# A change to a kernel

A Trainium2 kernel in raw Bass. Each change is traced through the code before it is run; then its result is given, and at the end why.

## The inputs

From the reference program:

~~~python
kernel_name = 'mk_seq_preln_d2_jaxref_r8_21b268'
~~~

The reference program's inputs, by name, type and shape:

~~~text
L0_attn_token_embeddings: float32 [8, 512, 128]
L0_attn_splat_positions: float32 [64, 128]
L0_attn_splat_log_scales: float32 [64]
L0_attn_splat_amplitudes: float32 [64]
L0_attn_Wv: float32 [128, 128]
L0_attn_Wo: float32 [128, 128]
L0_ffn_weight: float32 [128, 128]
L0_ffn_ln_gamma: float32 [128]
L0_ffn_ln_beta: float32 [128]
L1_attn_Wqa: float32 [128, 64]
L1_attn_Wqb: float32 [64, 128]
L1_attn_Wkva: float32 [128, 32]
L1_attn_Wkvb: float32 [32, 64]
L1_attn_Wout: float32 [128, 128]
L1_attn_bout: float32 [128]
L1_ffn_w_router: float32 [16, 128]
L1_ffn_gate_up_proj: float32 [16, 128, 512]
L1_ffn_down_proj: float32 [16, 256, 128]
L1_ffn_w_gate: float32 [256, 128]
L1_ffn_w_up: float32 [256, 128]
L1_ffn_w_down: float32 [128, 256]
~~~

## The kernel

This version passes the check below. Parts that the changes do not touch are left out, as marked.

~~~python
from contextlib import ExitStack
import numpy as np
import concourse.bass as bass
from concourse import mybir
F32, BF16 = mybir.dt.float32, mybir.dt.bfloat16
I32, U32 = mybir.dt.int32, mybir.dt.uint32
ALU = mybir.AluOpType
ACT = mybir.ActivationFunctionType
AX = mybir.AxisListType.X
REDUCE_ADD, REDUCE_MAX = bass.bass_isa.ReduceOp.add, bass.bass_isa.ReduceOp.max
P = 128
B, T = 8, 512
TILES = T // P
NSPLAT = 64
H, KVH, HD = 16, 4, 8
GRP = H // KVH
QC, KC = H * HD, KVH * HD
RC = QC + KC
NE, FE = 16, 256
# ... lines 20 to 23 left out
ROW = 2 * P + 1
# ... lines 25 to 37 left out
HALF = P // 2
SHIFT_ROW = 48
# ... lines 40 to 45 left out
PLAN = {(0, 1): [('SPLITA', 1)],
# ... lines 47 to 65 left out
 (3, 4): [('DOWN', -1), ('CT', 1)]}
DVE_STEPS = {'AVT': [('AVT', 0)],
 'DOWN': [('DOWN', 3)],
# ... lines 69 to 94 left out
SCATTER_AT = {(0, 2): 0, (0, 5): 1, (0, 8): 2, (1, 1): 3}
AV_AT = {9: [(0, 0)], 1: [(1, 1), (1, 3)], 3: [(1, 2)]}
AV_COPY_AT, CLIP_AT, VALUES_AT = 3, (0, 6), (0, 4)
PRE_PIECES = ("Y", "T2", "QKV0", "QKV1", "SPLITA", "SPLITB", "CT", "UP0", "UP1")
CT_OF = {0: 1, 1: 2, 2: 3, 3: 0}
def plan(prev, nxt):
    out, n = {}, {"pre": 0, "post": 0}
    for kv in range(KVH):
        for u in range(UNITS):
            for name, off in PLAN.get((kv, u), ()):
                if (off < 0 and not prev) or (off > 0 and not nxt):
                    continue
                bank = "pre" if name in PRE_PIECES else "post"
                out.setdefault((kv, u), []).append((name, off, n[bank]))
                n[bank] += 1
    return out, n
def steps_of(order, steps):
    out = {}
    for (kv, u), pieces in order.items():
        for name, off, n in pieces:
            for step, delay in steps.get(name, ()):
                out.setdefault(divmod(kv * UNITS + u + delay, UNITS), []).append((step, name, off, n))
    return out
PRE_USES, POST_USES = plan(True, True)[1]["pre"], plan(True, True)[1]["post"]
HEAD = [("Y", 0), ("T2", 0), ("QKV0", 0), ("QKV1", 0), ("Y", 1), ("SPLITA", 0), ("SPLITB", 0),
        ("T2", 1), ("QKV0", 1), ("QKV1", 1)]
HEAD_MAX = {("T2", 1): range(0, 4), ("QKV0", 1): range(4, UNITS)}
SELECT_AT = {("SPLITB", 0): 0, ("T2", 1): 1, ("QKV0", 1): 2, ("QKV1", 1): 3}
HEAD_USES = len(HEAD) + 1
# ... lines 124 to 130 stand in the diff
    return b // 2 + b % 2
def rows_copied(item):
    kv, i = divmod(item, 3)
    if kv == 0:
        return (1, None, 2)[i]
    return 4 * kv - 2 + (1, 3, 4)[i]
def pre_use(b, n):
    return HEAD_USES + (n if isinstance(b, int) and b == 0 else FIRST_PRE + PRE_USES * (b - 1) + n)
def post_use(b, n):
    return n if isinstance(b, int) and b == 0 else FIRST_POST + POST_USES * (b - 1) + n
def tail_use(name):
    same = [x for x in TAIL if (x in PRE_PIECES) == (name in PRE_PIECES)]
    first = pre_use(B - 1, plan(True, False)[1]["pre"]) if name in PRE_PIECES else post_use(B, 0) + 1
    return first + same.index(name)
def bank_uses(name, b, kv=None):
    if isinstance(b, int) and (name, b) in HEAD:
        return HEAD.index((name, b)) + 1
    if name == "CT" and kv == 0 and isinstance(b, int) and b == 0:
        return HEAD_USES
    if name in TAIL and isinstance(b, int) and b == B - 1:
        return tail_use(name) + 1
    off = {0: 1, None: None}.get(kv, 0) if name == "CT" else next(o for v in PLAN.values() for p, o in v if p == name)
    body = b - off
    order, _ = plan(not isinstance(body, int) or body > 0, not isinstance(body, int) or body < B - 1)
    n = next(n for (slot, u), v in order.items() for p, o, n in v if p == name and (kv is None or CT_OF[slot] == kv))
    return (pre_use if name in PRE_PIECES else post_use)(body, n) + 1
def max_bank(b, kv, u):
    return (UNITS * (KVH * b + kv) + u) % MAX_BANKS
def last_units(b, kv, u):
    return UNITS * (kv - 2) + u if b == B - 1 and kv >= 2 else None
# ... lines 161 to 184 left out
def build(nc, ins, out):
    ctx = ExitStack()
    with ctx:
# ... lines 188 to 196 left out
        xres = sb("xres", [P, B + 1, TILES, P])
# ... lines 198 to 204 left out
        two = range(2)
# ... lines 206 to 210 left out
        before = sb("before", [P, P], BF16)
# ... lines 212 to 233 left out
        down_t = sb("down_t", [P, 2, P])
# ... lines 235 to 274 left out
        av_sb = [output_tile([P, T]) for i in two]
        rden = sb("rden", [P, TILES, 2 * GRP])
        o_tok = [output_tile([P, TILES, P]) for i in two]
        o_t = output_tile([P, T])
        st3, mv3, rs3 = sb("st3", [P, TILES, 6]), sb("mv3", [P, TILES, 2]), sb("rs3", [P, 4, TILES])
        xn3, xt3 = sb("xn3", [P, TILES, P]), sb("xt3", [P, T])
        lmax, score = sb("lmax", [P, TILES]), sb("score", [P, 2, TILES])
        top, pri = sb("top", [P, TILES, NE]), sb("pri", [P, TILES])
        onehot = sb("onehot", [P, TILES + 1, NE], BF16)
        place, place_s = sb("place", [P, TILES, NE]), sb("place_s", [P, TILES])
        place_i = [sb(f"place_i{i}", [P, TILES], U32) for i in two]
        th, sg = sb("th", [P, T]), sb("sg", [P, T])
        hid = sb("hid", [P, 2, T])
        rows = [sb(f"rows{i}", [P, TILES, ROW]) for i in two]
        pad_rows = sb("pad_rows", [P, ROW])
        cnt, cnt_i, ntile_i = sb("cnt", [P, NE]), sb("cnt_i", [P, NE], I32), sb("ntile_i", [P, NE], I32)
        ntile, ends = sb("ntile", [P, NE]), sb("ends", [P, NE])
        slot_no = sb("slot_no", [P, 1])
        ended, s_tmp = sb("ended", [P, NE]), sb("s_tmp", [P, NE])
        s_val = sb("s_val", [P, 6])
        s_tab, s_row = sb("s_tab", [P, 2]), sb("s_row", [2, P], I32)
        base_i = sb("base_i", [1, NE], I32)
        slot = [expert_tile([P, ROW]) for i in range(OUT_R)]
        d_xt = [expert_tile([P, P]) for i in two]
        d_th = [expert_tile([P, FE]) for i in two]
        d_h = [expert_tile([P, FE]) for i in two]
        d_ht = [expert_tile([P, FE]) for i in two]
        d_out = [expert_tile([P, P]) for i in range(OUT_R)]
        last_th, last_sg = w_ring[0:2], w_ring[2:4]
        bank = [ctx.enter_context(nc.psum_tensor(f"bank{i}", [P, T], F32)) for i in range(8)]
        MAXB, SCB, AVB, PREB, POSTB = bank[0:3], bank[3:5], bank[5], bank[6], bank[7]
        SELB = bank[3:6] + bank[7:8]
        XTB, D2B, EGB, OB, ZTB = bank[0:2], bank[2], bank[3], bank[4:6], bank[6:8]
        GT_AT = TILES * NSPLAT
        M_AT = GT_AT + NSPLAT
        names = """w_p w_small w_ffn w_attn w_moe w_rope w_experts
            const_pool const_dve ident_ready s_dve s_act s_pe1 s_copy1 s_pe2 s_copy2 beta_part wq_ready
            x_loaded0 x_loaded1 x_loaded2 x_loaded3
            a_stats a_rstd a_mid a_xn a_xt_ps a_xt a_d2_ps a_d2 a_e_ps a_e a_gt_ps a_gt a_et a_m_ps a_m a_o_ps a_den a_x1
            a_stats2 a_rstd2 a_zn a_zt_ps a_zt a_zmax zlim_part zlim_row zlim_one zlim_all zlim
            pre_full pre_free post_full post_free
            zclip x2 arg2 arg3 a_arg a_arg2 xbias rstd2 centred2 xn2_ready rope_mul v_ready rope_add part_hi rest_lo part_mid part_lo
            sel_zero sel_ready first_ps first_rows first_keys parts_stored0 parts_stored1 parts_loaded0 parts_loaded1
# ... lines 318 to 324 stand in the diff
        block = ctx.enter_context(nc.Block())
        @block.sync
        def _(sp):
            load = lambda dst, src, sm: sp.dma_start(dst, src).then_inc(s[sm], 16)
            for q in lanes:
                load(xres[:, q], x_d[q], f"x_loaded{q}")
            load(w_in["p"][:], ins["p"], "w_p")
            with nc.allow_non_contiguous_dma(reason="columns of one value for each partition"):
                load(logs[:], ins["logs"].rearrange("(p a) -> p a", a=1), "w_small")
                load(amp[:], ins["amp"].rearrange("(p a) -> p a", a=1), "w_small")
                load(gamma_c[:], ins["gamma"].rearrange("(p a) -> p a", a=1), "w_small")
                load(beta_c[:], ins["beta"].rearrange("(p a) -> p a", a=1), "w_small")
            for n in ("wv", "wo"):
                load(w_in[n][:], ins[n], "w_attn")
            load(w_in["wffn"][:], ins["wffn"], "w_ffn")
            for n in ("wqa", "wqb", "wkva", "wkvb"):
                load(w_in[n][:], ins[n], "w_attn")
            load(w_in["bout"][:], ins["bout"].rearrange("(a f) -> a f", a=1), "w_attn")
            load(w_in["router"][:], ins["router"], "w_moe")
            load(w_in["wg"][:], ins["wg"].rearrange("(c p) f -> p c f", p=P), "w_moe")
            load(w_in["wu"][:], ins["wu"].rearrange("(c p) f -> p c f", p=P), "w_moe")
            load(w_in["wd"][:], ins["wd"], "w_moe")
            for q in lanes:
                sp.wait_ge(s[f"x_loaded{q}"], 16)
                load(xres[:, LANES + q], x_d[LANES + q], f"x_loaded{q}")
            load(rope_c[:], ins["rope_c"], "w_rope")
            load(rope_s[:], ins["rope_s"], "w_rope")
            wout_rows = ins["wout"].rearrange("(a e c d) f -> a c e d f", a=2, e=2, d=HD)
            for pair in two:
# ... lines 354 to 357 left out
            sp.wait_ge(s["pad_ready"], 1)
            sp.dma_start(rows_d[NE * CAP:NE * CAP + P, :], pad_rows[:]).then_inc(s["pads_sent"], 16)
            sp.wait_ge(s["const_pool"], 20)
            def parts_to_rows(b, par, past):
                sp.wait_ge(s["pre_free"], bank_uses("SPLITB", b))
# ... lines 363 to 376 left out
            def shift_to_rows(b, par, kv, groups):
                g = kv % 2
                sp.wait_ge(s["pre_free"], bank_uses("CT", b, kv))
# ... lines 380 to 401 left out
            sp.wait_ge(s["table"], 1)
            for e in range(PADS_SP):
                end = sp.value_load(base_i[0:1, e:e + 1], min_val=0, max_val=NE * CAP)
                sp.dma_start(rows_d[bass.ds(end, P), :], pad_rows[:]).then_inc(s["pads_sent"], 16)
            for i in two:
                sp.wait_ge(s[f"rows_sent{i}"], 16 * TILES * B // 2)
            sp.wait_ge(s["pads_sent"], 16 * (NE + 1))
            sp.wait_ge(s["table_ready"], 1)
# ... lines 410 to 424 left out
        def _(pool):
# ... lines 426 to 459 left out
            def centre1(b):
                if b >= 3:
                    pool.wait_ge(s["a_gt_ps"], b - 2)
                g.tensor_tensor(a_xn[b % 3][:], xres[:, b], wide(f_rs[:, b, 2]), ALU.add).then_inc(s["a_mid"], 1)
# ... lines 464 to 478 left out
            def res(b):
                return xres[:, b] if isinstance(b, int) else xres[:, bass.ds(b, 1)].rearrange("p a j f -> p (a j) f")
            def norm2(b):
                pool.wait_ge(s["arg2"], 2 * b + 2)
                root(rs2[:, 1], rs2[:, 0], "rstd2")
                g.tensor_tensor(xn2[:], res(b), wide(rs2[:, 2]), ALU.add).then_inc(s["centred2"], 1)
# ... lines 485 to 487 left out
            def norm3(b):
# ... lines 489 to 492 left out
                g.tensor_tensor(xn3[:], res(b), wide(rs3[:, 2]), ALU.add).then_inc(s["centred3"], 1)
# ... lines 494 to 496 left out
            def expert_in(b, par, past):
                pool.wait_ge(s["xn3_ready"], b + 1)
                pool.wait_ge(s["route"], 5 * b + 5)
                pool.wait_ge(s[f"rows_sent{par}"], 16 * TILES * past)
                g.tensor_tensor(rows[par][:, :, 0:P], xn3[:], wide(score[:, 1]), ALU.mult).then_inc(s["expert_in"], 1)
            def values(b, par, n):
                pool.wait_ge(s["pre_free"], n)
                if not isinstance(b, int) or b >= 2:
                    pool.wait_ge(s["av_ps"], 4 * KVH * (b - 1))
                for e in two:
                    dst = vv[par][:].rearrange("p j (a e) c -> p (j a) e c", e=2)[:, :, e, 16 * e:16 * e + HD]
                    g.tensor_copy(dst, v_next[:].rearrange("p j (a e d) -> p (j a) e d", e=2, d=HD)[:, :, e]).then_inc(s["v_ready"], 1)
            def xbias(b):
                pool.wait_ge(s["centred2"], b + 1)
                xb = res(b)
                g.tensor_tensor(xb, xb, bout_rows[:].unsqueeze(1).to_broadcast([P, TILES, P]), ALU.add)\
                 .then_inc(s["xbias"], 1)
            def add(b, hf):
                if not isinstance(b, int) or 2 * b + hf:
                    pool.wait_ge(s["rest_lo"], 2 * b + hf)
                pool.wait_ge(s["rope_mul"], 6 * b + 3 * hf + 3)
                g.tensor_tensor(rot[:], rot_c[:], rot_s[:], ALU.add).then_inc(s["rope_add"], 1)
            def part_rest(b, hf):
                if not isinstance(b, int) or 2 * b + hf:
                    pool.wait_ge(s["part_lo"], 2 * b + hf)
                pool.wait_ge(s["part_hi"], 2 * b + hf + 1)
                g.tensor_tensor(rest[:], rot[:], parts[:, 2 * hf:2 * hf + 2, :, 0], ALU.subtract).then_inc(s["rest_lo"], 1)
            def part_low(b, hf):
                pool.wait_ge(s["part_mid"], 2 * b + hf + 1)
# ... lines 526 to 533 stand in the diff
                    g.tensor_tensor(idle_pool[:, 0:1], idle_pool[:, 1:2], idle_pool[:, 1:2], ALU.add)
                g.indirect_dma_start(rows_d, bass.IndirectOffsetOnAxis(place_i[par][:, j:j + 1], 0), rows[par][:, j, :],
                                     None, bounds_check=NE * CAP - 1, oob_is_err=False)\
                 .then_inc(s[f"rows_sent{par}"], 16)
            for b in two:
                norm2(b)
                xbias(b)
                for hf in two:
                    add(b, hf)
                    part_rest(b, hf)
                    part_low(b, hf)
                if b == 0:
                    values(0, 0, HEAD.index(("QKV1", 0)) + 1)
            def body(b, par, past, prev=True, nxt=True):
                steps = steps_of(plan(prev, nxt)[0], POOL_STEPS)
                before_prev = past + par - 1 if not isinstance(past, int) or prev else 0
                for kv in range(KVH):
                    for u in range(UNITS):
                        if (kv, u) in SCATTER_AT and b >= 2:
                            down_scatter(b - 2, par, SCATTER_AT[kv, u])
                        if (kv, u) == VALUES_AT and nxt:
                            values(b + 1, 1 - par, bank_uses("QKV1", b + 1))
                        for step, name, off, _ in steps.get((kv, u), ()):
                            if step == "NORM3":
                                norm3(b - 1)
                            elif step == "EXPERT_IN":
                                expert_in(b - 1, 1 - par, before_prev)
                            elif step == "NORM2":
                                norm2(b + 2)
                            elif step == "XBIAS":
                                xbias(b + 2)
                            else:
                                {"ADD": add, "REST": part_rest, "LOW": part_low}[step](b + 2, int(name[3]))
# ... lines 567 to 588 left out
        def _(act):
# ... lines 590 to 605 left out
            for dst, src in ((wvt[:], bank[0][:, 0:128]), (splat_t[:], bank[0][:, 128:192]),
                             (wqat[:], bank[0][0:64, 192:320]), (wkvat[:], bank[0][0:32, 320:448]),
                             (router_t[:], bank[0][:, 448:464]), (gate_t[:], bank[1][:, 0:256]),
                             (up_t[:], bank[1][:, 256:512]), (down_t[:], bank[2][:, 0:256].rearrange("p (c f) -> p c f", c=2))):
# ... lines 610 to 633 left out
            def centre_z(b):
# ... lines 635 to 637 left out
                for j in range(TILES):
                    a.activation(a_zn[b % 2][:, j], xres[:, b, j], ACT.Identity, bias=a_rs[:, b, 3, j:j + 1], scale=a_rs[:, b, 1, j:j + 1])\
# ... lines 640 to 647 left out
            def t2(b, n):
                act.wait_ge(s["pre_full"], n + 1)
                a.copy(xt2[:], PREB[:]).then_inc(s["pre_free"], 1)
            def high(b, hf):
                act.wait_ge(s["rope_add"], 2 * b + hf + 1)
                if hf == 0 and (not isinstance(b, int) or b > 0):
                    act.wait_ge(s["pre_full"], bank_uses("SPLITB", b - 1))
# ... lines 655 to 658 left out
            def split_a(b, n, par, past):
# ... lines 660 to 662 left out
                a.copy(qt[:, 0:2], PREB[:].bitcast(BF16).rearrange("p (c t) -> p c t", c=2)).then_inc(s["pre_free"], 1)
            def split_b(b, n):
                act.wait_ge(s["pre_full"], n + 1)
                both = PREB[:].bitcast(BF16)
                a.copy(qt[:, 2], both[:, 0:T])
                a.copy(kt[:], both[0:3 * KC, T:2 * T]).then_inc(s["pre_free"], 1)
            def ct(gb, kv, n, groups):
                act.wait_ge(s["pre_full"], n + 1)
                act.wait_ge(s[f"shift_loaded{kv % 2}"], 32 * groups)
                a.copy(shift_t[kv % 2][:], PREB[:].bitcast(BF16)[0:2 * GRP * TILES, 0:P]).then_inc(s["pre_free"], 1)
            def ot(b, n):
                act.wait_ge(s["post_full"], n + 1)
                a.copy(o_t[:], POSTB[:]).then_inc(s["post_free"], 1)
            def t3(b, n):
                act.wait_ge(s["post_full"], n + 1)
                a.copy(xt3[:], POSTB[:]).then_inc(s["post_free"], 1)
# ... lines 679 to 681 left out
            def gate(b, n, hf):
                act.wait_ge(s["post_full"], n + 1)
                a.activation(th[:], POSTB[:], ACT.Tanh, scale=0.5).then_inc(s["tanh_g"], 1)
            def av_copy(b, pair):
                act.wait_ge(s["av_ps"], 4 * (KVH * b + 2 * pair + 2))
                a.copy(av_sb[pair][:], AVB[:]).then_inc(s["av_copied"], 1)
# ... lines 688 to 758 left out
            for name in TAIL:
                n = tail_use(name)
# ... lines 761 to 766 left out
            for hf in two:
                act.wait_ge(s["last_inner"], 2 * hf + 1)
                a.activation(last_th[hf][:], bank[2 * hf][:], ACT.Tanh, scale=0.5).then_inc(s["tanh_g"], 1)
            act.wait_ge(s["table"], 1)
            for e in range(PADS_SP, NE):
                end = act.value_load(base_i[0:1, e:e + 1], min_val=0, max_val=NE * CAP)
                a.dma_start(rows_d[bass.ds(end, P), :], pad_rows[:]).then_inc(s["pads_sent"], 16)
# ... lines 774 to 800 left out
        def _(dve):
# ... lines 802 to 821 left out
            v.tensor_reduce(small_s(3), squares[:], AX, ALU.add).then_inc(s["s_dve"], 1)
# ... lines 823 to 827 left out
            v.tensor_reduce(small[:, 8:9], w_in["wffn"][:], AX, ALU.add, apply_absolute_value=True).then_inc(s["beta_part"], 1)
# ... lines 829 to 834 left out
            def res(b):
                if isinstance(b, int):
                    return lambda j: xres[:, b, j]
                return lambda j: xres[:, bass.ds(b, 1), j].rearrange("p a f -> p (a f)")
            def front(b):
# ... lines 840 to 842 left out
                v.tensor_scalar(f_rs[:, b, 0], f_mv[:, b, :, 1], LN_EPS, None, ALU.add).then_inc(s["a_arg"], 1)
                v.tensor_scalar(f_rs[:, b, 2], f_mv[:, b, :, 0], -1.0, None, ALU.mult).then_inc(s["a_arg"], 1)
            def tables():
                dve.wait_ge(s["s_copy2"], 5)
                v.tensor_scalar(small[:, 10:11], small[:, 9:10], 1.0 / (P * P), EPS_BETA, ALU.mult, ALU.add).then_inc(s["wq_ready"], 1)
# ... lines 848 to 859 left out
                v.memset(xres[:, B], 1.0).then_inc(s["const_dve"], 1)
# ... lines 861 to 866 left out
                v.tensor_copy(pad_rows[:, 2 * P:ROW].bitcast(I32), s_val[:, 1:2].bitcast(I32)).then_inc(s["pad_ready"], 1)
                dve.wait_ge(s["s_dve"], 10)
                v.tensor_copy(e_base[:], e_start[:]).then_inc(s["s_dve"], 1)
            def distance(b):
                dve.wait_ge(s["a_d2_ps"], b + 1)
                v.tensor_scalar(a_et[b % 3], D2B[0:NSPLAT, :], small_s(2), 0.0, ALU.add, ALU.min).then_inc(s["a_d2"], 1)
# ... lines 873 to 877 left out
            def attended(b, h):
# ... lines 879 to 881 left out
                v.tensor_scalar(den[:, 0, 2 * h:2 * h + 2], o[:, :, P], EPS_SPLAT, None, ALU.add).then_inc(s["a_den"], 1)
# ... lines 883 to 885 left out
                for j in two:
                    xb = res(b)(2 * h + j)
                    v.scalar_tensor_tensor(xb, o[:, j, 0:P], den[:, 1, 2 * h + j:2 * h + j + 1], xb, ALU.mult, ALU.add)\
                     .then_inc(s["a_x1"], 1)
            def stats_z(b):
# ... lines 891 to 893 left out
                v.tensor_scalar(a_rs[:, b, 0], a_mv[:, b, :, 1], 1.0 + FFN_LN_EPS, LN_EPS * FFN_LN_EPS, ALU.mult, ALU.add)\
# ... lines 895 to 930 left out
            def y(b, n):
                dve.wait_ge(s["pre_full"], n + 1)
                xb = xres[:, b] if isinstance(b, int) else xres[:, bass.ds(b, 1)].rearrange("p a j f -> p (a j) f")
                v.scalar_tensor_tensor(xb, PREB[:].rearrange("p (j f) -> p j f", j=TILES), small[:, 5:6], xb, ALU.mult, ALU.add)\
                 .then_inc(s["pre_free"], 1)
            def stats2(b, half):
                if half == 0:
                    dve.wait_ge(s["pre_free"], bank_uses("Y", b))
# ... lines 939 to 942 left out
                v.tensor_scalar(rs2[:, 0], mv2[:, :, 1], LN_EPS, None, ALU.add).then_inc(s["arg2"], 1)
                v.tensor_scalar(rs2[:, 2], mv2[:, :, 0], -1.0, None, ALU.mult).then_inc(s["arg2"], 1)
            def qkv(b, n, hf, part):
# ... lines 946 to 948 left out
                o = PREB[:, 0:2 * (RC + KC)].rearrange("p (j f) -> p j f", j=2)
# ... lines 950 to 985 left out
            def avt(b, par, pair, n):
                dve.wait_ge(s["post_full"], n + 1)
                o = POSTB[:].rearrange("p (j h c) -> p j h c", j=TILES, h=2 * GRP)
                v.reciprocal(rden[:], o[:, :, :, HD]).then_inc(s["o_rden"], 1)
                dve.wait_ge(s["o_rden"], 2 * b + pair + 1)
                v.tensor_tensor(o_tok[par][:, :, HALF * pair:HALF * (pair + 1)].rearrange("p j (h d) -> p j h d", h=2 * GRP),
                                o[:, :, :, 0:HD], rden[:].unsqueeze(3).to_broadcast([P, TILES, 2 * GRP, HD]), ALU.mult)\
                 .then_inc(s["post_free"], 1)
            def outp(b, n):
                dve.wait_ge(s["post_full"], n + 1)
                dve.wait_ge(s["xbias"], b + 1)
                xb = xres[:, b] if isinstance(b, int) else xres[:, bass.ds(b, 1)].rearrange("p a j f -> p (a j) f")
                v.tensor_tensor(xb, POSTB[:].rearrange("p (j f) -> p j f", j=TILES), xb, ALU.add).then_inc(s["post_free"], 1)
            def stats3(b, half):
                if half == 0:
                    dve.wait_ge(s["post_free"], bank_uses("OUTP", b))
# ... lines 1002 to 1005 left out
                v.tensor_scalar(rs3[:, 0], mv3[:, :, 1], LN_EPS, None, ALU.add).then_inc(s["arg3"], 1)
                v.tensor_scalar(rs3[:, 2], mv3[:, :, 0], -1.0, None, ALU.mult).then_inc(s["arg3"], 1)
            def router(b, n, part):
                lg = POSTB[:, 0:TILES * NE].rearrange("p (j e) -> p j e", j=TILES)
# ... lines 1010 to 1013 left out
                elif part == 1:
                    dve.wait_ge(s["route"], 5 * b + 1)
                    v.tensor_tensor(top[:], lg, wide(lmax[:]), ALU.is_ge).then_inc(s["post_free"], 1)
                elif part == 2:
                    dve.wait_ge(s["post_free"], n + 1)
# ... lines 1019 to 1026 left out
            def expert_in(b, par, past):
                dve.wait_ge(s["score_tanh"], b + 1)
                v.tensor_scalar(score[:, 1], score[:, 0], 0.5, 0.5, ALU.mult, ALU.add).then_inc(s["route"], 1)
                dve.wait_ge(s[f"rows_sent{par}"], 16 * TILES * past)
                num = token_no[:, b] if isinstance(b, int) else token_no[:, bass.ds(b, 1)].rearrange("p a j -> p (a j)")
                v.tensor_copy(rows[par][:, :, 2 * P].bitcast(I32), num).then_inc(s["numbered"], 1)
            def gate(b, n, hf):
                if hf:
                    dve.wait_ge(s["pre_free"], bank_uses("UP0", b))
                dve.wait_ge(s["tanh_g"], 2 * b + hf + 1)
                v.scalar_tensor_tensor(sg[:], th[:], 1.0, POSTB[:], ALU.add, ALU.mult).then_inc(s["post_free"], 1)
            def up(b, n, hf):
                dve.wait_ge(s["post_free"], bank_uses(f"GATE{hf}", b))
                dve.wait_ge(s["pre_full"], n + 1)
                v.tensor_tensor(hid[:, hf], sg[:], PREB[:], ALU.mult).then_inc(s["pre_free"], 1)
            def rank(b, par, n, part):
                if part == 0:
                    dve.wait_ge(s["post_full"], n + 1)
                    r = POSTB[:, 0:TILES * NE].rearrange("p (j e) -> p j e", j=TILES)
                    v.tensor_tensor(place[:], r, e_base[:].unsqueeze(1).to_broadcast([P, TILES, NE]), ALU.add)\
                     .then_inc(s["place_ready"], 1)
                elif part == 1:
                    dve.wait_ge(s["place_ready"], 4 * b + 1)
                    v.tensor_tensor(e_base[:], POSTB[:, TILES * NE:(TILES + 1) * NE], e_base[:], ALU.add)\
                     .then_inc(s["post_free"], 1)
                    v.tensor_tensor(place[:], place[:], onehot[:, 0:TILES], ALU.mult).then_inc(s["place_ready"], 1)
                elif part == 2:
                    dve.wait_ge(s["place_ready"], 4 * b + 2)
                    v.tensor_reduce(place_s[:], place[:], AX, ALU.add).then_inc(s["place_ready"], 1)
# ... lines 1056 to 1058 left out
            def carry(b, par, n):
                dve.wait_ge(s["post_full"], n + 1)
                xb = xres[:, b] if isinstance(b, int) else xres[:, bass.ds(b, 1)].rearrange("p a j f -> p (a j) f")
                v.scalar_tensor_tensor(rows[par][:, :, P:2 * P], POSTB[:].rearrange("p (j f) -> p j f", j=TILES), 0.5, xb,
                                       ALU.mult, ALU.add).then_inc(s["post_free"], 1)
# ... lines 1064 to 1083 left out
            def body(b, par, past, prev=True, nxt=True):
                steps = steps_of(plan(prev, nxt)[0], DVE_STEPS)
                before_prev = past + par - 1 if not isinstance(past, int) or prev else 0
                for kv in range(KVH):
                    for u in range(UNITS):
# ... lines 1089 to 1093 left out
                        for name, _, off, n in steps.get((kv, u), ()):
# ... lines 1095 to 1117 left out
                            elif name == "DOWN":
                                carry(b - 1, 1 - par, post)
# ... lines 1120 to 1127 left out
            for name in TAIL:
                n = tail_use(name)
                if name == "OUTP":
# ... lines 1131 to 1133 left out
                    dve.wait_ge(s["arg3"], 2 * B)
                    dve.wait_ge(s["rstd3"], B)
                    dve.wait_ge(s["expert_in"], B - 1)
                    for j in range(TILES):
                        last = v.tensor_scalar(xn3[:, j], xres[:, B - 1, j], rs3[:, 2, j:j + 1], rs3[:, 1, j:j + 1], ALU.add, ALU.mult)
                    last.then_inc(s["xn3_ready"], 1)
                elif name == "ROUTER":
                    for part in range(5):
                        router(B - 1, n, part)
                    expert_in(B - 1, 1, B // 2 - 1)
                elif name == "RANK":
                    rank(B - 1, 1, n, 0)
                    rank(B - 1, 1, n, 1)
                    dve.wait_ge(s["post_free"], n + 1)
                    v.tensor_copy(base_i[:], e_base[0:1, :]).then_inc(s["table"], 1)
                    rank(B - 1, 1, n, 2)
                    rank(B - 1, 1, n, 3)
            for hf in two:
                dve.wait_ge(s["tanh_g"], 2 * B - 1 + hf)
                v.scalar_tensor_tensor(last_sg[hf][:], last_th[hf][:], 1.0, bank[2 * hf][:], ALU.add, ALU.mult).then_inc(s["last_sg"], 1)
                dve.wait_ge(s["last_sg"], hf + 1)
                dve.wait_ge(s["last_inner"], 2 * hf + 2)
                v.tensor_tensor(hid[:, hf], last_sg[hf][:], bank[2 * hf + 1][:], ALU.mult).then_inc(s["last_hid"], 1)
            v.tensor_tensor(cnt[:], e_base[:], e_start[:], ALU.subtract).then_inc(s["table"], 1)
            dve.wait_ge(s["table"], 2)
            v.tensor_scalar(cnt_i[:], cnt[:], float(P - 1), None, ALU.add).then_inc(s["table"], 1)
            dve.wait_ge(s["table"], 3)
            v.tensor_scalar(ntile_i[:], cnt_i[:], P.bit_length() - 1, None, ALU.logical_shift_right).then_inc(s["table"], 1)
            dve.wait_ge(s["table"], 4)
# ... lines 1163 to 1180 stand in the diff
            dve.wait_ge(s["table"], 14)
            v.tensor_scalar(s_tab[:, 0:1], s_val[:, 4:5], float(NE * CAP), None, ALU.min).then_inc(s["table"], 1)
            dve.wait_ge(s["table_ps"], 1)
            v.tensor_copy(s_row[:], bank[4][0:2, 0:P]).then_inc(s["table_ready"], 1)
            def d_step(n, r):
                p = r % 2
                dve.wait_ge(s["d_tanh"], n + 1)
                v.scalar_tensor_tensor(d_th[p][:], d_th[p][:], 1.0, bank[2 + p][:, 0:FE], ALU.add, ALU.mult)\
                 .then_inc(s["d_sg"], 1)
                dve.wait_ge(s["d_sg"], n + 1)
                if not isinstance(n, int) or n >= 2:
                    dve.wait_ge(s["d_ht_ps"], n - 1)
                v.tensor_tensor(d_h[p][:], d_th[p][:], bank[2 + p][:, FE:2 * FE], ALU.mult).then_inc(s["d_hid"], 1)
            def d_output(n, r, past):
                dve.wait_ge(s["d_dn_ps"], n + 1)
                dve.wait_ge(s[f"out_sent{r}"], 16 * past)
                dve.wait_ge(s[f"slot_in{r}"], 16 * past + 16)
                v.scalar_tensor_tensor(d_out[r][:], bank[6 + r % 2][:, 0:P], 0.5, slot[r][:, P:2 * P], ALU.mult, ALU.add)\
                 .then_inc(s["d_out_ready"], 1)
            def d_slot(n, r, past):
                if not isinstance(n, int) or n + 1 < SLOTS:
                    d_step(n + 1, r + 1)
                if not isinstance(n, int) or n > 0:
                    back = (r - 1) % OUT_R
                    d_output(n - 1, back, past - (r == 0))
            d_step(0, 0)
            for n in range(OUT_R):
                d_slot(n, n, 0)
            for i in range(1, FULL):
# ... lines 1210 to 1215 left out
        def _(pe):
            t = nc.tensor
            mm = lambda o, l, r, start=True, stop=True: t.matmul(o, l, r, start=start, stop=stop)
# ... lines 1219 to 1235 left out
            mm(bank[3][:, 0:128], wvt[:], w_in["wo"][:]).then_inc(s["s_pe2"], 1)
            mm(bank[3][:, 128:256], wqat[:], w_in["wqb"][:]).then_inc(s["s_pe2"], 1)
            mm(bank[3][:, 256:288], wkvat[:], kv_cols[:, :, 0]).then_inc(s["s_pe2"], 1)
            mm(bank[3][:, 288:320], wkvat[:], kv_cols[:, :, 1]).then_inc(s["s_pe2"], 1)
            mm(bank[3][:, 320:384], ones[0:NSPLAT, :], diag_a[:]).then_inc(s["s_pe2"], 1)
            mm(bank[3][:, 384:512], ones[0:1, :], w_in["bout"][:]).then_inc(s["s_pe2"], 1)
            pe.wait_ge(s["beta_part"], 1)
            mm(bank[2][:, 256:257], ones[:], small[:, 8:9]).then_inc(s["s_pe2"], 1)
            pe.wait_ge(s["s_copy2"], 5)
            def keep_warm(n, at=0):
                for _ in range(n):
                    mm(bank[at][:], identb[:], zt[:, B, 0:2 * P].bitcast(BF16))
            def turn_tiles(dst, src, idn=None):
                for j in range(TILES):
                    last = t.transpose(dst[:, P * j:P * j + P], src(j), ident[:])
                return last
# ... lines 1252 to 1254 left out
            def distance(b):
# ... lines 1256 to 1258 left out
                mm(D2B[0:NSPLAT, :], splat_t[:], a_xt[b % 2][:], stop=False)
                pe.wait_ge(s["a_xt"], 2 * b + 2)
                mm(D2B[0:NSPLAT, :], a_rows[:], a_sq[b % 2][:], start=False).then_inc(s["a_d2_ps"], 1)
            def turn_e(b):
# ... lines 1263 to 1265 left out
                mm(EGB[:, 0:NSPLAT], a_et[b % 3][:, 0:P], ident[0:NSPLAT, 0:NSPLAT])
                for j in range(1, TILES):
                    last = t.transpose(EGB[:, NSPLAT * j:NSPLAT * j + NSPLAT], a_et[b % 3][:, P * j:P * j + P], ident[0:NSPLAT, 0:NSPLAT])
                last.then_inc(s["a_e_ps"], 1)
            def gather(b):
                pe.wait_ge(s["a_e"], b + 1)
                for j in range(TILES):
                    last = mm(EGB[:, GT_AT:M_AT], a_xn[b % 3][:, j], a_e[b % 2][:, j], j == 0, j == TILES - 1)
                last.then_inc(s["a_gt_ps"], 1)
            def mix(b):
                pe.wait_ge(s["a_gt"], b + 1)
                mm(EGB[0:NSPLAT, M_AT:M_AT + P], a_gt[b % 2][:], wvo[:]).then_inc(s["a_m_ps"], 1)
            def attend(b, h):
# ... lines 1279 to 1281 left out
                for j in two:
                    tile = 2 * h + j
                    last = mm(OB[h][:, (P + 1) * j:(P + 1) * (j + 1)], a_et[b % 3][:, P * tile:P * tile + P], a_m[b % 2][:])
                last.then_inc(s["a_o_ps"], 1)
# ... lines 1286 to 1312 left out
            mm(EGB[:, 0:1], ones[0:1, :], zlim[0:1, 1:2]).then_inc(s["zlim_all"], 1)
# ... lines 1314 to 1319 left out
            def post_bank(n):
                if not isinstance(n, int) or n > 0:
                    pe.wait_ge(s["post_free"], n)
            def y(b, n):
                pre_bank(n)
                pe.wait_ge(s["zclip"], b + 1)
                for j in range(TILES):
                    last = mm(PREB[:, P * j:P * j + P], zc[:, P * j:P * j + P], wq[:])
                last.then_inc(s["pre_full"], 1)
            def t2(b, n):
                pre_bank(n)
                pe.wait_ge(s["xn2_ready"], b + 1)
                turn_tiles(PREB, lambda j: xn2[:, j]).then_inc(s["pre_full"], 1)
            def qkv(b, n, hf):
                pre_bank(n)
                for j in two:
                    c = P * (2 * hf + j)
                    last = mm(PREB[:, (RC + KC) * j:(RC + KC) * (j + 1)], xt2[:, c:c + P], wqkv[:])
                last.then_inc(s["pre_full"], 1)
            def split_a(b, n):
                pre_bank(n)
                pe.wait_ge(s["part_lo"], 2 * b + 2)
                both = PREB[:].bitcast(BF16)
                for c in two:
                    for j in range(TILES):
                        last = t.transpose(both[:, T * c + P * j:T * c + P * j + P], parts[:, j, 0:QC, c], identb[:])
                last.then_inc(s["pre_full"], 1)
            def split_b(b, n):
                pre_bank(n)
                both = PREB[:].bitcast(BF16)
                for j in range(TILES):
                    t.transpose(both[:, P * j:P * j + P], parts[:, j, 0:QC, 2], identb[:])
                for j in range(TILES):
                    last = t.transpose(both[0:3 * KC, T + P * j:T + P * j + P], parts[:, j, QC:RC].rearrange("p k c -> p (k c)"), identb[:])
                last.then_inc(s["pre_full"], 1)
            def ct(gb, kv, n):
                pre_bank(n)
                pe.wait_ge(s["shift_split"], 2 * (KVH * gb + kv) + 2)
                t.transpose(PREB[:].bitcast(BF16)[0:2 * GRP * TILES, 0:P], shift[kv % 2][:].rearrange("p r c n -> p (r c n)"), identb[:])\
                 .then_inc(s["pre_full"], 1)
            def avt(b, pair, n):
                post_bank(n)
                pe.wait_ge(s["av_copied"], 2 * b + pair + 1)
                turn_tiles(POSTB, lambda j: av_sb[pair][:, P * j:P * j + P]).then_inc(s["post_full"], 1)
            def ot(b, par, n):
                post_bank(n)
                turn_tiles(POSTB, lambda j: o_tok[par][:, j]).then_inc(s["post_full"], 1)
            def outp(b, n):
                post_bank(n)
                for j in range(TILES):
                    last = mm(POSTB[:, P * j:P * j + P], o_t[:, P * j:P * j + P], w_in["wout"][:])
                last.then_inc(s["post_full"], 1)
            def t3(b, n):
                post_bank(n)
                pe.wait_ge(s["xn3_ready"], b + 1)
                turn_tiles(POSTB, lambda j: xn3[:, j]).then_inc(s["post_full"], 1)
            def router(b, n):
                post_bank(n)
                for j in range(TILES):
                    last = mm(POSTB[:, NE * j:NE * j + NE], xt3[:, P * j:P * j + P], router_t[:])
                last.then_inc(s["post_full"], 1)
            def inner(b, n, w, hf, pre=False):
                (pre_bank if pre else post_bank)(n)
                mm((PREB if pre else POSTB)[:], w[:, P * hf:P * hf + P], xt3[:]).then_inc(s["pre_full" if pre else "post_full"], 1)
            def rank(b, n):
# ... lines 1385 to 1387 left out
                mm(POSTB[:, 0:(TILES + 1) * NE], before[:], hot, True, False)
                for k in range(1, TILES + 1):
                    last = mm(POSTB[:, NE * k:(TILES + 1) * NE], onesb[:], hot[:, 0:NE * (TILES + 1 - k)], False, k == TILES)
                last.then_inc(s["post_full"], 1)
            def down_shared(b, n):
                post_bank(n)
                pe.wait_ge(s["pre_free"], bank_uses("UP1", b))
                down_products()
            def down_products():
                for j in range(TILES):
                    for c in two:
                        last = mm(POSTB[:, P * j:P * j + P], hid[:, c, P * j:P * j + P], down_t[:, c], c == 0, c == 1)
                last.then_inc(s["post_full"], 1)
            def last_inner(i, w, hf):
                mm(bank[i][:], w[:, P * hf:P * hf + P], xt3[:]).then_inc(s["last_inner"], 1)
# ... lines 1403 to 1418 left out
            def max_piece(b, par, kv, u, i):
# ... lines 1420 to 1422 left out
                mm(o[:, at:at + n], q8[par][HALF * r:HALF * r + SHIFT_ROW, 2 * kv + j, P * qtile:P * qtile + P],
                   k8[par][HALF * r:HALF * r + SHIFT_ROW, kv, 0:n], i == 0, False)
            def max_mask(b, kv, u, part):
                r, pieces = MAX_UNITS[u]
                half, o = slice(HALF * r, HALF * r + HALF), diagonal(MAXB[max_bank(b, kv, u)], [at + n - P for _, _, at, n in pieces])
                if part == 0:
                    mm(o, (pick if r else identb)[half], over(causal[2 if r else 0][half], pieces), False, False)
                else:
                    mm(o[:, :, HALF:P], (identb if r else pick)[half], over(causal[0 if r else 1][half, HALF:P], pieces), False, True)\
# ... lines 1432 to 1441 left out
            def score_piece(b, par, kv, u, i):
# ... lines 1443 to 1445 left out
                rows = slice(HALF * r, HALF * r + SHIFT_ROW + 2)
                mm(o[:, at:at + n], k8[par][rows, kv, P * ktile:P * ktile + P], q8[par][rows, 2 * kv + j, P * ktile:T], i == 0, False)
            def score_mask(b, kv, u, part):
                r, pieces = SCORE_UNITS[u]
                half, o = slice(HALF * r, HALF * r + HALF), diagonal(bank[score_bank(b, kv, u)], [at for _, _, at, _ in pieces])
                if part == 0:
                    mm(o[:, :, 0:HALF], (pick if r else identb)[half], over(causal_t[2 if r else 0][half, 0:HALF], pieces), False, False)
                else:
                    mm(o, (identb if r else pick)[half], over(causal_t[0 if r else 1][half], pieces), False, True).then_inc(s["score_ps"], 1)
# ... lines 1455 to 1475 left out
            def av(b, par, kv, ktile):
# ... lines 1477 to 1483 left out
                for u, (r, pieces) in enumerate(SCORE_UNITS):
                    for k, j, at, n in pieces:
                        if k == ktile:
                            c = 32 * (2 * j + r)
                            last = t.matmul(AVB[c:c + 32, P * ktile:T], vv[par][:, ktile, kv], w_ring[u][:, at:at + n],
                                            start=kv % 2 == 0 and ktile == AV_ORDER[0], stop=kv % 2 == 1 and ktile == AV_ORDER[-1])
                last.then_inc(s["av_ps"], 1)
            def select(kv):
# ... lines 1492 to 1495 left out
                for i in range(3):
# ... lines 1497 to 1502 left out
                    if i == 1:
                        last = mm(o, sel_k[:, kv], kt[:])
                    else:
                        half = slice(HALF * (j // 4), HALF * (j // 4) + HALF)
                        for c in range(3):
                            last = mm(o, sel_q[half, j % 4, c], qt[half, c], c == 0, c == 2)
                    last.then_inc(s["first_ps"], 1)
# ... lines 1510 to 1519 left out
            def body(b, par, past, prev=True, nxt=True):
                order, _ = plan(prev, nxt)
                for kv in range(KVH):
                    for u in range(UNITS):
                        for name, off, n in order.get((kv, u), ()):
# ... lines 1525 to 1553 left out
                            elif name == "DOWN":
# ... lines 1555 to 1563 left out
                                av(b, par, kv, ktile)
                            elif prev or kv:
                                av(*((b, par, kv - 1) if kv else (b - 1, 1 - par, KVH - 1)), ktile)
            body(0, 0, 0, prev=False)
            for i in range(B // 2 - 1):
                body(i * 2 + 1, 1, i)
                body(i * 2 + 2, 0, i + 1)
            body(B - 1, 1, B // 2 - 1, nxt=False)
            for ktile in AV_ORDER[1:]:
                av(B - 1, 1, KVH - 1, ktile)
            avt(B - 1, 1, post_use(B, 0))
            for name in TAIL:
                n = tail_use(name)
                if name == "OT":
                    ot(B - 1, 1, n)
                elif name == "OUTP":
                    outp(B - 1, n)
                    pe.wait_ge(s["max_done"], KVH * UNITS * B)
                    keep_warm(WARM_NORM)
                elif name == "T3":
                    t3(B - 1, n)
                elif name == "ROUTER":
                    router(B - 1, n)
                    last_inner(0, gate_t, 0)
                    last_inner(1, up_t, 0)
                elif name == "RANK":
                    rank(B - 1, n)
                    last_inner(2, gate_t, 1)
                    last_inner(3, up_t, 1)
# ... lines 1593 to 1604 stand in the diff
                t.transpose(bank[r % 2][:, 0:P], slot[r % OUT_R][:, 0:P], ident[:]).then_inc(s["d_xt_ps"], 1)
            def d_gate_up(n, r, e):
                pe.wait_ge(s["d_xt_ready"], n + 1)
                mm(bank[2 + r % 2][:], d_xt[r % 2][:], gate_up[:, bass.ds(e, 1)].rearrange("p a f -> p (a f)"))\
                  .then_inc(s["d_gu_ps"], 1)
            def d_turn_inner(n, r):
                pe.wait_ge(s["d_hid"], n + 1)
                for c in two:
                    last = t.transpose(bank[4 + r % 2][:, P * c:P * c + P], d_h[r % 2][:, P * c:P * c + P], ident[:])
                last.then_inc(s["d_ht_ps"], 1)
            def d_down(n, r, e):
                pe.wait_ge(s["d_ht_ready"], n + 1)
                if not isinstance(n, int) or n >= 2:
                    pe.wait_ge(s["d_out_ready"], n - 1)
                for c in two:
                    last = mm(bank[6 + r % 2][:, 0:P], d_ht[r % 2][:, P * c:P * c + P],
                              down[:, bass.ds(e, 1), c].rearrange("p a f -> p (a f)"), c == 0, c == 1)
                last.then_inc(s["d_dn_ps"], 1)
            numbers = {}
            def expert(n):
                if n not in numbers:
                    numbers[n] = pe.value_load(s_row[1:2, n:n + 1], min_val=0, max_val=NE - 1)
                return numbers[n]
            d_turn(0, 0, 0)
            d_turn(1, 1, 0)
            d_gate_up(0, 0, expert(0))
            expert(1)
            for n in range(SLOTS):
                r = n % OUT_R
# ... lines 1634 to 1671 left out
~~~

## The check

Each version is built for the chip and then run in the instruction-level simulator with its race detector on. The run must end, and the outputs must be finite and agree with the reference within bounds. A version can fail by a data race, a semaphore race, a deadlock, NaN or inf, wrong values, a read of memory that it has not written, or a refusal by the build. The simulator fills memory that was never written with NaN and refuses most reads of bytes that still belong to an earlier tile. The race detector takes semaphore waits and drains, with what follows from them, as order. Queue order serves between TensorE's matmuls and transposes, except in the row-tile case below; on another engine it does not order a compute instruction's write after an earlier compute instruction's read, whatever the distance. It also counts as data races, when nothing orders them, two engines on one PSUM bank and 32-partition quadrant, reads included; two matmuls from different row tiles of one tiling mode into one bank and quadrant; and two Pool instructions in which different Q7 cores both read or both write the same 16 partitions, the cores being counted from each operand's start partition. A wait on an engine's compute instruction covers its earlier compute instructions. Most reads of SBUF or PSUM bytes last written under another tensor's name are refused, padding included.

## Change 1, to the kernel above

~~~diff
--- before.py
+++ after.py
@@ -124,7 +124,7 @@
 FIRST_PRE, FIRST_POST = plan(False, True)[1]["pre"], plan(False, True)[1]["post"]
 TAIL = ["OT", "OUTP", "T3", "ROUTER", "RANK", "DOWN"]
 PADS_SP = 9
-WARM_NORM, WARM_SLOT = 16, 24
+WARM_NORM, WARM_SLOT = 16, 28
 WARM_HEAD = {("Y", 0): 3, ("T2", 0): 22, ("QKV0", 0): 2, ("QKV1", 0): 4, ("Y", 1): 6, ("SPLITA", 0): 11, ("SPLITB", 0): 4}
 WARM_SELECT = 4
 def stores(b):
@@ -318,7 +318,7 @@
             max_ps max_done max_joined shift_split shift_loaded0 shift_loaded1
             score_ps exp_done av_ps av_copied o_rden stats3 rstd3 centred3 xn3_ready
             route score_tanh expert_in tanh_g place_ready numbered
-            rows_sent0 rows_sent1 pads_sent pad_ready table table_ps table_ready last_inner last_sg last_hid
+            rows_sent0 rows_sent1 pads_sent pad_ready table table_ps table_ready last_inner last_sg last_hid last_down last_rows
             slot_in0 slot_in1 slot_in2 slot_in3 slot_in4 slot_in5 slot_in6 slot_in7 d_xt_ps d_xt_ready d_gu_ps d_tanh d_sg d_hid d_ht_ps d_ht_ready d_dn_ps
             d_out_ready out_sent0 out_sent1 out_sent2 out_sent3 out_sent4 out_sent5 out_sent6 out_sent7""".split()
         s = {n: sem(n) for n in names}
@@ -526,8 +526,11 @@
                 g.tensor_tensor(parts[:, 2 * hf:2 * hf + 2, :, 2], rest[:], parts[:, 2 * hf:2 * hf + 2, :, 1], ALU.subtract)\
                  .then_inc(s["part_lo"], 1)
             def down_scatter(b, par, j):
+                if b == B - 1:
+                    pool.wait_ge(s["last_rows"], j + 1)
+                elif j == 0:
+                    pool.wait_ge(s["post_free"], bank_uses("DOWN", b))
                 if j == 0:
-                    pool.wait_ge(s["post_free"], bank_uses("DOWN", b))
                     pool.wait_ge(s["expert_in"], b + 1)
                     pool.wait_ge(s["numbered"], b + 1)
                     pool.wait_ge(s["place_ready"], 4 * b + 4)
@@ -1163,18 +1166,25 @@
             v.tensor_copy(ntile[:], ntile_i[:]).then_inc(s["table"], 1)
             dve.wait_ge(s["table"], 5)
             v.tensor_tensor_scan(ends[:], ones[:, 0:NE], ntile[:], 0.0, ALU.mult, ALU.add).then_inc(s["table"], 1)
-            carry(B - 1, 1, tail_use("DOWN"))
+            def last_carry(j):
+                dve.wait_ge(s["last_down"], j + 1)
+                v.scalar_tensor_tensor(rows[1][:, j, P:2 * P], POSTB[:, P * j:P * j + P], 0.5, xres[:, B - 1, j],
+                                       ALU.mult, ALU.add).then_inc(s["last_rows"], 1)
+            last_carry(0)
             dve.wait_ge(s["table"], 6)
             v.tensor_scalar(ended[:], ends[:], slot_no[:, 0:1], None, ALU.is_le).then_inc(s["table"], 1)
+            last_carry(1)
             dve.wait_ge(s["table"], 7)
             v.tensor_reduce(s_val[:, 0:1], ended[:], AX, ALU.add).then_inc(s["table"], 1)
             v.tensor_tensor(s_tmp[:], ended[:], ntile[:], ALU.mult).then_inc(s["table"], 1)
+            last_carry(2)
             dve.wait_ge(s["table"], 9)
             v.tensor_reduce(s_val[:, 1:2], s_tmp[:], AX, ALU.add).then_inc(s["table"], 1)
             v.tensor_scalar(s_tab[:, 1:2], s_val[:, 0:1], float(NE - 1), None, ALU.min).then_inc(s["table"], 1)
             dve.wait_ge(s["table"], 11)
             v.tensor_tensor(s_val[:, 2:3], slot_no[:], s_val[:, 1:2], ALU.subtract).then_inc(s["table"], 1)
             v.tensor_scalar(s_val[:, 3:4], s_val[:, 0:1], float(CAP), None, ALU.mult).then_inc(s["table"], 1)
+            last_carry(3)
             dve.wait_ge(s["table"], 13)
             v.scalar_tensor_tensor(s_val[:, 4:5], s_val[:, 2:3], float(P), s_val[:, 3:4], ALU.mult, ALU.add)\
              .then_inc(s["table"], 1)
@@ -1593,12 +1603,15 @@
                 elif name == "DOWN":
                     post_bank(n)
                     pe.wait_ge(s["last_hid"], 2)
-                    down_products()
+                    for j in range(TILES):
+                        for c in two:
+                            last = mm(POSTB[:, P * j:P * j + P], hid[:, c, P * j:P * j + P], down_t[:, c], c == 0, c == 1)
+                        last.then_inc(s["last_down"], 1)
             pe.wait_ge(s["table"], 15)
             t.transpose(bank[4][0:2, 0:P], s_tab[:], ident[:]).then_inc(s["table_ps"], 1)
             pe.wait_ge(s["table_ready"], 1)
             keep_warm(WARM_SLOT)
-            pe.wait_ge(s["post_free"], tail_use("DOWN") + 1)
+            pe.wait_ge(s["last_rows"], TILES)
             pe.wait_ge(s["w_experts"], 32)
             def d_turn(n, r, past):
                 pe.wait_ge(s[f"slot_in{r % OUT_R}"], 16 * (past + r // OUT_R) + 16)
~~~

### Trace

**1. The diff, hunk by hunk.**
- `WARM_SLOT` goes from 24 to 28: more `keep_warm` matmuls into `bank[0]` in the tail.
- Two semaphores are added, `last_down` and `last_rows`.
- `down_scatter`: for `b == B - 1` each `j` waits `last_rows >= j + 1`. Other `b` keep the `post_free` wait at `j == 0`.
- DVE tail: one `carry(B - 1, 1, tail_use("DOWN"))` becomes four `last_carry(j)`. Each reads `POSTB[:, P*j:P*j+P]` (`bank[7]`) and `xres[:, 7, j]`, and writes `rows[1][:, j, P:2P]`. They are interleaved with the `table` chain.
- PE tail `DOWN`: `down_products()` is replaced by the same eight matmuls, with a `last_down` increment after each `j`.
- PE: the wait `post_free >= tail_use("DOWN") + 1` becomes `last_rows >= 4`.

**2. WARM_SLOT.** `keep_warm(WARM_SLOT)` runs `mm(bank[0][:], identb[:], zt[:, B, 0:2*P].bitcast(BF16))`, with the same operands as before and four more trips. The earlier readers of `bank[0]` in the tail are ACT's tanh and the DVE's `last_sg[0]` product. PE has waited `last_hid >= 2`, and the DVE increments `last_hid` after the `last_sg` reads. The first `last_sg` product itself waits `tanh_g`, so ACT's read is also covered. The later user `d_turn` writes `bank[0]` from PE too, so queue order serves.

**3. Semaphores.** The printed name list, with the two additions, comes to about 143 names, and the hardware has 256, of which some are reserved. `last_down` is incremented by PE only (values 1 to 4), `last_rows` by the DVE only (1 to 4). PE and the DVE each retire these compute increments in order, and no second producer can meet these waits.

**4. Removed waits and increments.** The old `carry` waited `post_full >= n + 1` and raised `post_free`. The old `down_products` raised `post_full`. In `TAIL`, `DOWN` is the last POST use, so no later `post_bank(n)` depends on the missing counts. The printed waits on that count were the one in PE, now `last_rows >= TILES`, and the one in `down_scatter` for `b = 7`, now `last_rows >= j + 1`. Does any printed line still wait on the removed counts? None does; the ACT tail lines 761 to 766 are left out and are not guessed at.

**5. Deadlock question.** PE reaches `DOWN` after `post_bank(n)`, which rank part 1 on the DVE satisfies, and after `last_hid >= 2`, which the DVE raises before its `table` additions. PE then issues all eight matmuls without waiting on the DVE, so `last_down` reaches 4. The DVE passes `last_carry(0)` through `last_carry(3)`, and `last_rows` reaches 4. PE's `table >= 15` follows from the same DVE stream, since no `last_carry` waits for anything after the matmuls. Pool's waits need `last_rows` 1, 2, 3, 4. No cycle appears.

**6. Data of `last_carry`.** For `j = 0` the slice is `POSTB[:, 0:128]`, complete after matmuls c = 0 and c = 1 of tile 0; the increment is on the c = 1 matmul. Does tile 1's `start=True` destroy tile 0's sums? The Trainium skill's PSUM page states that `first_mm` clears only bits, not data, and tile 0 needs no further accumulation. Values at tile 0 are therefore right as numbers. Operand legality: one PSUM input, one SBUF input, fp32 output in SBUF; shapes are all `[P, P]`. That closes.

**7. `rows[1]` and `xres`.** The writes `rows[1][:, j, P:2P]` follow `expert_in(B - 1, 1, B // 2 - 1)` on the DVE, which waits `rows_sent1 >= 16*TILES*3`, so earlier scatters have finished reading. Pool's scatter of `j` waits `last_rows >= j + 1`, and for the other columns `expert_in`, `numbered` and `place_ready` at `j == 0`. The scatter reads `rows[1][:, j, :]` only, while `last_carry(j+1)` writes a different `j`. No overlap.

**8. The bank itself.** All four tiles of `POSTB` lie in one bank: `[P, T]` F32 is 512 × 4 = 2048 bytes, that is `bank[7]`, partitions 0 to 127, all four quadrants. PE issues:
- j = 0: two matmuls to columns 0:128, then `last_down` = 1.
- j = 1: two matmuls to 128:256, then `last_down` = 2.
- j = 2, j = 3 likewise, to 4.

Between tiles PE has no wait. The DVE's `last_carry(0)` does `dve.wait_ge(s["last_down"], 1)` and then reads `POSTB[:, 0:128]`. That wait covers the matmuls of tile 0 and PE's earlier ones only. Does another line order tile 1's matmuls against that read? On the DVE side the neighbouring waits are on `table`, which the DVE itself increments, and before that `last_inner`, raised by PE earlier than `DOWN`. On the PE side the first wait that follows a DVE read of this bank is `table >= 15`, after all eight matmuls. Nothing makes tile 1 wait for `last_rows >= 1`, and nothing makes `last_carry(0)` wait for `last_down >= 4`.

**9. Same check for the other trips.** `last_carry(1)` waits for 2 and stands unordered against the matmuls of tiles 2 and 3. `last_carry(2)` waits for 3 and stands unordered against tile 3. `last_carry(3)` waits for 4 and is safe. So three of the four reads share `bank[7]`, in all quadrants, with unordered TensorE writes. Disjoint columns do not help: the PSUM page says the collision is per bank and quadrant, not per address, and the check counts it so. The old code had one read after `post_full >= n + 1`, behind all eight matmuls, which is why it was clean.

**10. Remaining place.** `d_down` later writes `bank[7]`; PE has passed `last_rows >= 4` by then, so all four reads are finished. `bank[4]` for the table transpose is untouched by the change.

**11. Weighing.** The only fault found is step 8's: `last_carry(0)` reads `bank[7]` while PE may still write columns 128 to 511 of it. The missing order is there on every schedule, and a detector that works from waits sees it whatever the timing. Nothing before it in the tail fails. The forecast is a data race, a PSUM bank conflict between TensorE and VectorE.

Verdict before the run: it fails with a data race (chance of passing: 4 in 100).

### Result

The version failed with a data race.

~~~text
PsumBankConflict: PSUM bank conflict (core 0): DVE READ(bank7) and the earlier PE WRITE(bank7) both use PSUM bank 7, partitions 0-31, and nothing orders them: the earlier instruction is PE instruction #3732 and engine DVE is only synchronized with PE instructions through #3726.
Prior Instruction I-11372 :  PE Matmult out=[dt.float32@bank7_set+384:[[512, 128], [1, 128]]] in=[dt.float32@down_t_set+128:[[256, 128], [1, 128]], dt.float32@hid_set+896:[[1024, 128], [1, 128]]] start_tensor_calc=False stop_tensor_calc=True tile_size=(128, 128) tile_position=(0, 0)  update:S[last_down]++1
Current Instruction I-5959 : DVE TensorScalarPtr wait:S[last_down]>=1 out=[dt.float32@rows1_set+128:[[1028, 128], [1, 128]]] in=[dt.float32@bank7_set:[[512, 128], [1, 128]], 0.5, dt.float32@xres_set+3584:[[4608, 128], [1, 128]]] op0=AluOpType.mult reverse0=False op1=AluOpType.add reverse1=False apply_transpose=False is_tensor_scalar_addr=False is_scalar_tensor_tensor=True is_tensor_tensor_scan=False negate_second_output=False  update:S[last_rows]++1
~~~

## Trying a fix

Step 8 found this fault: PE #3732 is tile 3's last matmul, writing `bank7_set+384`, while the DVE reads `bank7_set` after `last_down>=1`, synchronized only through #3726. Step 9 names the same slip for `last_carry(1)` and `last_carry(2)`, so each tile needs its own bank.

~~~diff
--- before.py
+++ after.py
@@ -1169,5 +1169,5 @@
             def last_carry(j):
                 dve.wait_ge(s["last_down"], j + 1)
-                v.scalar_tensor_tensor(rows[1][:, j, P:2 * P], POSTB[:, P * j:P * j + P], 0.5, xres[:, B - 1, j],
+                v.scalar_tensor_tensor(rows[1][:, j, P:2 * P], bank[(7, 1, 2, 3)[j]][:, P * j:P * j + P], 0.5, xres[:, B - 1, j],
                                        ALU.mult, ALU.add).then_inc(s["last_rows"], 1)
             last_carry(0)
@@ -1606,5 +1606,5 @@
                     for j in range(TILES):
                         for c in two:
-                            last = mm(POSTB[:, P * j:P * j + P], hid[:, c, P * j:P * j + P], down_t[:, c], c == 0, c == 1)
+                            last = mm(bank[(7, 1, 2, 3)[j]][:, P * j:P * j + P], hid[:, c, P * j:P * j + P], down_t[:, c], c == 0, c == 1)
                         last.then_inc(s["last_down"], 1)
             pe.wait_ge(s["table"], 15)
~~~

Each read now waits for the only two `DOWN` matmuls of its bank. Banks 1 to 3 are free by then: `last_hid >= 2` follows the DVE reads and, through `tanh_g`, the ACT reads. `keep_warm` uses bank 0, the table transpose bank 4, and `d_turn` follows `last_rows >= TILES`. The new risk is a left-out line that touches banks 1 to 3 or still waits for the removed counts; it is small. Chance of passing: 90 in 100.

The patched version passed the check.

The run confirms that the three moved tiles close the conflict and that no left-out line clashes with banks 1 to 3 in the simulator; the patched version was not run on a chip. It cures the fault and adds no order. The overlap and the scatter per tile stay; the cost is three more banks held until `last_rows` reaches 4. Making every `last_carry` wait `last_down >= TILES` would also close it, but would give up that overlap.

## Why change 1 failed

The deciding rule is that a conflict goes by bank and 32-partition quadrant, whatever the columns; the check and the Trainium skill's PSUM page give it. Before the change one wait in `carry`, on `post_full`, stood behind all eight matmuls. On a chip the failing version could raise `PSUM_COLLISION` and return wrong data whenever the accesses overlap; the page measured this for a matmul racing a VectorE copy.

The trace in hindsight. The forecast before the first run was right, and step 8 decided it.

Step 3's "about 143 names" is a loose count: the printed list has 140 with the two additions. Step 5 is false in "which the DVE raises before its `table` additions": the `base_i` copy raises `table` to 1 in `RANK`, before `last_hid`; the deadlock conclusion stands.

Step 4 left ACT lines 761 to 766 unseen. The patched version keeps the changed waits and counts and passed, so that doubt is settled as far as the simulator goes.

To carry over. When one wait on a finished PSUM result is split into a wait per slice, check whether the slices share a bank and quadrant. If they do, each early read needs an order against the matmuls still writing the other slices, even at disjoint columns.
